# Packed last hidden chunk of the turned expert weights: storing, loading and splitting it in two parts instead of three, with recounted semaphores

A Trainium2 kernel in raw Bass, reviewed for correctness before it was run.

## The reference

~~~python
import numpy as np
import jax
import jax.numpy as jnp
def _softmax(x, axis=-1):
    return jax.nn.softmax(x, axis=axis)
def _gelu(x):
    return jax.nn.gelu(x, approximate=True)
def _silu(x):
    return jax.nn.silu(x)
def _sigmoid(x):
    return jax.nn.sigmoid(x)
def _layernorm(x, axis=-1, eps=1e-05):
    m = jnp.mean(x, axis=axis, keepdims=True)
    v = jnp.var(x, axis=axis, keepdims=True)
    return (x - m) / jnp.sqrt(v + eps)
def _scatter_add(tgt, idx, src, axis=0):
    return tgt.at[idx].add(src)
def _segment_sum(src, seg, n):
    return jax.ops.segment_sum(src, seg, n)
kernel_name = 'mk_xattn_ffn_d1_seqx_r4_22bbc0'
def setup_inputs(seed: int=0):
    np.random.seed(seed)
    _w = jnp.asarray
    def _rec_inputs():
        import jax
        import jax.numpy as jnp
        _rk = jax.random.key(seed)
        x = 0.0003765 + 1 * jax.random.normal(jax.random.fold_in(_rk, 1), (8, 256, 512), jnp.float32)
        _lenS = 256 - jax.random.randint(jax.random.fold_in(_rk, 7), (8,), 0, max(1, 256 // 4) + 1, jnp.int32)
        _lenS2 = 256 - jax.random.randint(jax.random.fold_in(_rk, 8), (8,), 0, max(1, 256 // 4) + 1, jnp.int32)
        _ctx_2048P = jax.random.normal(jax.random.fold_in(_rk, 11), (8, 16, 512), jnp.float32)
        _ctx_2048c = jax.random.dirichlet(jax.random.fold_in(_rk, 511), 0.3 * jnp.ones((16,), jnp.float32), (8, 256))
        _ctx_2048t = jnp.einsum('bsk,bkd->bsd', _ctx_2048c, _ctx_2048P)
        _ctx_2048t = _ctx_2048t * jax.lax.rsqrt(jnp.mean(jnp.square(_ctx_2048t)) + 1e-12) * 0.953939
        ctx_2048 = -0.000292821 + 1.00034 * (_ctx_2048t + 0.3 * jax.random.normal(jax.random.fold_in(_rk, 611), (8, 256, 512), jnp.float32))
        return (x, ctx_2048)
    x, ctx_2048 = _rec_inputs()
    def _L0_xattn_setup():
        import jax, jax.numpy as jnp
        import numpy as np
        key = jax.random.key(seed)
        k1, k2, k3, k4, k5 = jax.random.split(key, 5)
        B, D_MODEL, L = (2, 256, 512)
        HEAD_DIM = 8
        H = D_MODEL // HEAD_DIM
        return {'k': jax.random.normal(k1, (B, D_MODEL, L), dtype=jnp.float32), 'v': jax.random.normal(k2, (B, D_MODEL, L), dtype=jnp.float32), 'q': jax.random.normal(k3, (B, D_MODEL, L), dtype=jnp.float32), 'ssm_kernel': jax.random.normal(k4, (H, L), dtype=jnp.float32), 'D': jax.random.normal(k5, (H,), dtype=jnp.float32), 'head_dim': HEAD_DIM}
    _L0_xattn_all = _L0_xattn_setup()
    _L0_xattn_in = {k: v for k, v in _L0_xattn_all.items() if k in ('ssm_kernel', 'D')}
    del _L0_xattn_all
    def _L0_ffn_setup():
        import jax, jax.numpy as jnp
        import numpy as np
        B, S, DIM = (2, 512, 512)
        E, K = (8, 2)
        H = DIM * 4 // 3
        key = jax.random.key(seed)
        ks = jax.random.split(key, 8)
        s = 0.02
        x = jax.random.normal(ks[0], (B, S, DIM), dtype=jnp.float32)
        sw1 = jax.random.normal(ks[1], (H, DIM), dtype=jnp.float32) * s
        sw2 = jax.random.normal(ks[2], (DIM, H), dtype=jnp.float32) * s
        sw3 = jax.random.normal(ks[3], (H, DIM), dtype=jnp.float32) * s
        ew1 = jax.random.normal(ks[4], (E, H, DIM), dtype=jnp.float32) * s
        ew2 = jax.random.normal(ks[5], (E, DIM, H), dtype=jnp.float32) * s
        ew3 = jax.random.normal(ks[6], (E, H, DIM), dtype=jnp.float32) * s
        wr = jax.random.normal(ks[7], (E, DIM), dtype=jnp.float32) * s
        return {'x': x, 'sw1': sw1, 'sw2': sw2, 'sw3': sw3, 'ew1': ew1, 'ew2': ew2, 'ew3': ew3, 'wr': wr}
    _L0_ffn_all = _L0_ffn_setup()
    _L0_ffn_in = {k: v for k, v in _L0_ffn_all.items() if k in ('sw1', 'sw2', 'sw3', 'ew1', 'ew2', 'ew3', 'wr')}
    del _L0_ffn_all
    return {'x': x, 'ctx_2048': ctx_2048, 'L0_xattn_ssm_kernel': _L0_xattn_in['ssm_kernel'], 'L0_xattn_D': _L0_xattn_in['D'], 'L0_ffn_sw1': _L0_ffn_in['sw1'], 'L0_ffn_sw2': _L0_ffn_in['sw2'], 'L0_ffn_sw3': _L0_ffn_in['sw3'], 'L0_ffn_ew1': _L0_ffn_in['ew1'], 'L0_ffn_ew2': _L0_ffn_in['ew2'], 'L0_ffn_ew3': _L0_ffn_in['ew3'], 'L0_ffn_wr': _L0_ffn_in['wr']}
def reference(x, ctx_2048, L0_xattn_ssm_kernel, L0_xattn_D, L0_ffn_sw1, L0_ffn_sw2, L0_ffn_sw3, L0_ffn_ew1, L0_ffn_ew2, L0_ffn_ew3, L0_ffn_wr):
    import jax
    import jax.numpy as jnp
    def _L0_xattn_ref(k, v, q, ssm_kernel, D, head_dim):
        import jax, jax.numpy as jnp
        import numpy as np
        B, HD, L = k.shape
        H = HD // head_dim
        fft_size = 2 * L
        k_ = k.reshape(B, H, head_dim, L)
        v_ = v.reshape(B, H, head_dim, L)
        q_ = q.reshape(B, H, head_dim, L)
        kv = jnp.einsum('bhil,bhjl->bijhl', k_, v_)
        kv_f = jnp.fft.rfft(kv, n=fft_size)
        kernel_f = jnp.fft.rfft(ssm_kernel, n=fft_size)
        y = jnp.fft.irfft(kv_f * kernel_f, n=fft_size)[..., :L]
        out = y + kv * D[None, None, None, :, None]
        out = jnp.einsum('bijhl,bhil->bjhl', out, q_)
        out = jnp.transpose(out, (0, 2, 1, 3)).reshape(B, H * head_dim, L)
        return out.astype(k.dtype)
    def _L0_ffn_ref(x, sw1, sw2, sw3, ew1, ew2, ew3, wr):
        import jax, jax.numpy as jnp
        import numpy as np
        B, S, DIM = (2, 512, 512)
        E, K = (8, 2)
        H = DIM * 4 // 3
        shared = jax.nn.silu(x @ sw1.T) * (x @ sw3.T) @ sw2.T
        logits = x @ wr.T
        probs = jax.nn.softmax(logits, axis=-1)
        top_p, top_i = jax.lax.top_k(probs, K)
        top_p = top_p / jnp.sum(top_p, axis=-1, keepdims=True)
        gates = jnp.sum(jax.nn.one_hot(top_i, E, dtype=x.dtype) * top_p[..., None], axis=-2)
        u = jnp.einsum('bsd,ehd->bseh', x, ew1)
        v = jnp.einsum('bsd,ehd->bseh', x, ew3)
        h = jax.nn.silu(u) * v
        eo = jnp.einsum('bseh,edh->bsed', h, ew2)
        return shared + jnp.einsum('bsed,bse->bsd', eo, gates)
    x = x + _L0_xattn_ref(ctx_2048, ctx_2048, _layernorm(x, axis=-1), L0_xattn_ssm_kernel, L0_xattn_D, 8)
    x = x + _L0_ffn_ref(_layernorm(x, axis=-1), L0_ffn_sw1, L0_ffn_sw2, L0_ffn_sw3, L0_ffn_ew1, L0_ffn_ew2, L0_ffn_ew3, L0_ffn_wr)
    return x
_drawn_inputs = setup_inputs
def setup_inputs(seed=0):
    import zlib
    import numpy as np
    out = dict(_drawn_inputs(seed))
    spreads = {}
    factors = {'L0_ffn_sw1': 8.0,
     'L0_ffn_sw2': 8.0,
     'L0_ffn_sw3': 8.0,
     'L0_ffn_ew1': 8.0,
     'L0_ffn_ew2': 8.0,
     'L0_ffn_ew3': 8.0,
     'L0_ffn_wr': 8.0}
    for name, (base, spread) in spreads.items():
        noise = np.random.default_rng([zlib.crc32(name.encode()), seed]).standard_normal(out[name].shape)
        drawn = base * np.exp(spread * noise) if base else spread * noise
        out[name] = jnp.asarray(drawn.astype(out[name].dtype))
    for name, factor in factors.items():
        out[name] = (out[name] * factor).astype(out[name].dtype)
    return out
~~~

## The kernel before

This version passed the check below.

Parts that the change does not touch are left out, as marked.

~~~python
from contextlib import ExitStack
import concourse.bass as bass
from concourse import mybir
F32 = mybir.dt.float32
F32R = mybir.dt.float32r
I32 = mybir.dt.int32
ALU = mybir.AluOpType
ACT = mybir.ActivationFunctionType
AX = mybir.AxisListType
P = 128
BATCH, CH, L = 8, 256, 512
HD = 8
HEADS = CH // HD
LB = L // P
TOK = BATCH * CH
TILES = TOK // P
HT = BATCH * HD
HH = HD // 2
OWN = BATCH * 2 * HH * HH
PAIRS = OWN + BATCH * HH * HH
EXPERTS = 8
HID = L * 4 // 3
NC = -(-HID // P)
TB = TOK // 512
TOPK = 2
ST = 256
STEPS = (TOK * TOPK + EXPERTS * (ST - 1)) // ST
SLOTS = STEPS * ST
BLOCKS = 3 * NC
HC = NC // 2
TURNED = EXPERTS * NC
KROW = P + L
EPS = 1e-5
def positive(value):
    return not isinstance(value, int) or value > 0
def rows_of(c):
    return min(P, HID - c * P)
W1_AT = 64
PICKED_STEP = 12
MIN_STEPS = TOK * TOPK // ST
TOKENS_AFTER = (1, 3)
def build(nc, x, ctx_in, ssm_kernel, d_skip, sw1, sw2, sw3, ew1, ew2, ew3, wr, out):
    kpad = nc.dram_tensor("kpad", (HEADS, KROW), F32, kind="Internal").ap()
    yn_dram = nc.dram_tensor("yn_rows", (TOK, L), F32, kind="Internal").ap()
    slot_entries = nc.dram_tensor("slot_entries", (SLOTS, 2), F32, kind="Internal").ap()
    turned_dram = nc.dram_tensor("turned_weights", (TURNED, P, 3 * L), F32, kind="Internal").ap()
    result_dram = nc.dram_tensor("result_by_slot", (SLOTS, L), F32, kind="Internal").ap()
    base = 16512
    place = {"at": base}
    def sb(name, shape, dt=F32, at=None):
# ... lines 51 to 53 left out
        if at is None:
            at = place["at"]
            place["at"] = at + (size + 31) // 32 * 32
        return nc.alloc_sbuf_tensor_at(name, shape, dt, offset=at)
    acc = sb("acc", [P, TILES, L])
    x_hi = sb("x_hi", [P, LB, TOK], F32R)
    x_lo = sb("x_lo", [P, LB, TOK], F32R)
    stage = place["at"]
    w1_hi = sb("w1_hi", [P, NC, LB, P], F32R)
    w1_lo = sb("w1_lo", [P, NC, LB, P], F32R)
    w3_hi = sb("w3_hi", [P, NC, LB, P], F32R)
    w3_lo = sb("w3_lo", [P, NC, LB, P], F32R)
# ... lines 66 to 157 left out
    with ExitStack() as stack:
        def sem(name):
            return stack.enter_context(nc.semaphore(name))
        banks = [stack.enter_context(nc.psum_tensor(f"bank{i}", [P, 512], F32)) for i in range(8)]
# ... lines 162 to 189 left out
        entries_written = sem("entries_written"); entries_in = sem("entries_in"); ids_copied = sem("ids_copied")
        w_in = [sem(f"w_in{i}") for i in range(2)]
        tokens_in = [sem(f"tokens_in{i}") for i in range(2)]
        nat_in = [sem(f"nat_in{i}") for i in range(2)]
        turned_copied = sem("turned_copied")
        turned_stored = [sem(f"turned_stored{i}") for i in range(2)]
        tokens_turned = sem("tokens_turned"); tokens_hi_ready = sem("tokens_hi_ready")
        tokens_lo_ready = sem("tokens_lo_ready")
        w_turned = sem("w_turned"); w_hi_ready = sem("w_hi_ready"); w_lo_ready = sem("w_lo_ready")
        u_done = sem("u_done"); v_done = sem("v_done"); silu_ready = sem("silu_ready")
        hidden_ready = sem("hidden_ready")
# ... lines 201 to 206 left out
        x_heads = x.rearrange("b (t s j) l -> t s b j l", s=2, j=HD)
        c_heads = ctx_in.rearrange("b (t s j) l -> t s b j l", s=2, j=HD)
        out_heads = out.rearrange("b (t s j) l -> t s b j l", s=2, j=HD)
        def split3(hi_a, lo_a, hi_b, lo_b):
            return ((hi_a, hi_b), (hi_a, lo_b), (lo_a, hi_b))
        def unit_no(step, c):
            return TB * NC + step * NC + c
        results = result_dram.rearrange("(k i p) l -> k p i l", i=ST // P, p=P)
        def split_with(k, c):
            return (k, NC - 1) if c == 1 else (k + 1, c - 2)
        def tokens_with(k, c, p):
            return (k + 1, TOKENS_AFTER.index(c - 1), 1 - p) if c - 1 in TOKENS_AFTER else None
        def weight_block(c, m, src, w1, w3, w2):
            rows = rows_of(c)
            if m < 2:
                src = src.rearrange("p (k c) -> p k c", c=P)
                if c == NC - 1:
                    cols = (slice(W1_AT, W1_AT + rows), slice(0, W1_AT))[m]
                    return w1[:, c, :, cols], src[:, :, 0:(rows, W1_AT)[m]]
                return (w1, w3)[m][:, c, :, :], src
            return w2[0:rows, c, :], src[0:rows, :]
        block = stack.enter_context(nc.Block())
        @block.sync
        def _(sp):
            sp.dma_start(krows[:, P:KROW], ssm_kernel).then_inc(kern_in, 16)
            sp.dma_start(d_col[:, :], d_skip.rearrange("(h o) -> h o", o=1)).then_inc(kern_in, 16)
            def load_tile(t, p):
                if not (isinstance(t, int) and t < 2):
                    used = sp.to_reg(t - 1)
                    sp.wait_ge(xn_ready, used)
                    sp.wait_ge(c_reversed, used)
                for s in range(2):
                    sp.dma_start(acc[s * HT:(s + 1) * HT, bass.ds(t, 1), :].rearrange("p o l -> p (o l)"),
                                 x_heads[bass.ds(t, 1), s, :, :, :].rearrange("o b j l -> (o b) j l")
                                 ).then_inc(x_in[p], 16)
                    sp.dma_start(c_raw[s * HT:(s + 1) * HT, p, :],
                                 c_heads[bass.ds(t, 1), s, :, :, :].rearrange("o b j l -> (o b) j l")
                                 ).then_inc(c_in[p], 16)
            def load_table(t, s):
# ... lines 246 to 251 left out
            def load_nat(q, e, c):
                w1, w3, w2 = (sw1, sw3, sw2) if e is None else (
                    w[bass.ds(e, 1), :, :].rearrange("o r c -> (o r) c") for w in (ew1, ew3, ew2))
                rows, slot_no = rows_of(c), c % 2
                if not (isinstance(q, int) and q < 2):
                    used = 3 * q - 3
                    sp.wait_ge(w_turned, used if isinstance(q, int) else sp.to_reg(used))
                for raw, w in ((w1_nat, w1), (w3_nat, w3)):
                    sp.dma_start(raw[0:rows, slot_no, :], w[c * P:c * P + rows, :]).then_inc(nat_in[slot_no], 16)
                sp.dma_start(w2_nat[:, slot_no, :, 0:rows],
                             w2[:, c * P:c * P + rows].rearrange("(d p) h -> p d h", p=P)
                             ).then_inc(nat_in[slot_no], 16)
            def store_turned(q, c):
                done = 3 * q + 3
                sp.wait_ge(turned_copied, done if isinstance(q, int) else sp.to_reg(done))
                sp.dma_start(turned_dram[bass.ds(q, 1), :, :].rearrange("o p l -> (o p) l"),
                             turned[:, c % 2, :]).then_inc(turned_stored[c % 2], 16)
            def store_yn(t):
                done = t + 1 if isinstance(t, int) else sp.to_reg(t + 1)
                sp.wait_ge(yn_ready, done)
                sp.dma_start(yn_dram.rearrange("(t p) l -> t p l", p=P)[bass.ds(t, 1), :, :
                                                                       ].rearrange("o p l -> (o p) l"),
                             yn[:, :]).then_inc(yn_stored, 16)
            load_tile(0, 0)
            load_tile(1, 1)
            sp.dma_start(wr_rows[:, :], wr).then_inc(wr_in, 16)
            sp.wait_ge(kern_skip, 1)
            sp.wait_ge(zeroed, 2)
            sp.dma_start(kpad, krows[:, :]).then_inc(kpad_written, 16)
# ... lines 281 to 289 left out
            def ahead(t, p, e):
                load = [(NC * e + HC * p + (i - 4), e - 1 if HC * p + i < 4 else e, (HC * p + i - 4) % NC)
                        for i in range(HC)]
                store = [(NC * e + HC * p + (i - 2 * HC), (HC * p + i) % NC) for i in range(HC)]
                tiles = not (isinstance(t, int) and t >= TILES)
                def load_chunk_ahead(i):
                    q, expert, c = load[i]
                    shared = isinstance(q, int) and q >= TURNED
                    load_nat(q, None if shared else expert, c)
# ... lines 299 to 313 left out
            ahead(3, 1, 1)
            with sp.Fori(2, TILES // 2) as half:
                for p in range(2):
                    ahead(2 * half + p, p, half)
            ahead(TILES, 0, EXPERTS)
            ahead(TILES + 1, 1, EXPERTS)
            store_yn(TILES - 1)
            for c in range(2, NC):
                load_nat(TURNED + c, None, c)
            sp.wait_ge(zeros_ready, 2)
            for k in range(MIN_STEPS, STEPS):
                sp.dma_start(results[k, :, :, :].rearrange("p i l -> p i l"),
                             w_raw[:, 0, 0:ST // P * L].rearrange("p (i l) -> p i l", l=L)
                             ).then_inc(results_cleared, 16)
            sp.wait_ge(entries_written, 16 * TOPK * TILES)
            sp.dma_start(entries[:, :, :], slot_entries.rearrange("(c p) o -> p c o", p=P),
                         allow_slow_non_contiguous=True).then_inc(entries_in, 16)
            def store_result(step, slot_no):
                copied = 4 * TB + 2 * step + 2
                sp.wait_ge(out_read, copied if isinstance(copied, int) else sp.to_reg(copied))
                sp.dma_start(results[bass.ds(step, 1), :, :, :].rearrange("o p i l -> (o p) i l"),
                             result[:, slot_no, :, :]).then_inc(result_stored[slot_no], 16)
            def load_step(step, back):
                expert = sp.value_load(expert_of_step[0:1, bass.ds(step, 1)], min_val=0, max_val=EXPERTS - 1)
                for c in range(NC):
                    split = BLOCKS * step + (BLOCKS + 3 * c - 3)
                    sp.wait_ge(w_lo_ready, split if isinstance(step, int) else sp.to_reg(split))
                    sp.dma_start(w_raw[:, c % 2, :],
                                 turned_dram.rearrange("(e c) p l -> e c p l", c=NC)[bass.ds(expert, 1), c, :, :
                                                                                    ].rearrange("o p l -> (o p) l")
                                 ).then_inc(w_in[c % 2], 16)
                    if c == 2 and back is not None:
                        store_result(step - 2, back)
            sp.wait_ge(results_cleared, 16 * (STEPS - MIN_STEPS))
            load_step(0, None)
            load_step(1, None)
            load_step(2, 0)
            with sp.Fori(1, (STEPS - 1) // 2) as half:
                load_step(2 * half + 1, 1)
                load_step(2 * half + 2, 0)
            with sp.Fori(0, TILES // 4) as quarter:
                added = sp.to_reg(quarter * (16 * TOPK) + 16 * TOPK)
                for i in range(4):
                    sp.wait_ge(results_added[i], added)
                    t = 4 * quarter + i
                    for s in range(2):
                        sp.dma_start(out_heads[bass.ds(t, 1), s, :, :, :].rearrange("o b j l -> (o b) j l"),
                                     acc[s * HT:(s + 1) * HT, bass.ds(t, 1), :].rearrange("p o l -> p (o l)")
                                     ).then_inc(out_written, 16)
            for i in range(2):
# ... lines 364 to 366 left out
        def _(pool):
# ... lines 368 to 396 left out
            def split_table(g, s):
# ... lines 398 to 400 left out
                nc.gpsimd.tensor_tensor(t_lo[:, s, :], t_raw[:, s, :], t_hi[:, s, :].bitcast(F32),
                                        ALU.subtract).then_inc(t_lo_ready, 1)
            def product(g, s, p, k, tile):
                if k == 0:
# ... lines 405 to 416 left out
            def split_odd(g, s, k):
                pool.wait_ge(kv_hi_ready, g * LB + (k + 1))
                nc.gpsimd.tensor_tensor(kv_lo[:, s, k, :], kv[:, k, :], kv_hi[:, s, k, :].bitcast(F32),
                                        ALU.subtract).then_inc(kv_lo_odd, 1)
            ln_tail(1, 0)
            for k in range(LB):
# ... lines 423 to 448 left out
                    split_table(2 * s + 2, 0)
                    product(2 * s + 2, 0, 1 - p, 3, s + 1)
                    split_odd(2 * s + 2, 0, 3)
            step(0, 0)
            step(1, 1)
            with pool.Fori(1, TILES // 2 - 1) as half:
                step(2 * half, 0)
                step(2 * half + 1, 1)
            step(TILES - 2, 0)
            step(TILES - 1, 1)
            ln_tail(2 * TILES, 1)
            for i in range(2):
                pool.wait_ge(turned_stored[i], 16 * (TURNED // 2))
            pool.wait_ge(w_turned, 3 * (TURNED + NC))
            nc.gpsimd.memset(w_raw[:, 0, 0:ST // P * L], 0.0).then_inc(zeros_ready, 1)
            pool.wait_ge(route_ready, 6)
            pool.wait_ge(entries_cleared, 16)
            with pool.Fori(0, TILES) as t:
                nc.gpsimd.tensor_copy(route_now[:, :], route[:, bass.ds(t, 1), :].rearrange("p o r -> p (o r)")
                                      ).then_inc(route_copied, 1)
                nc.gpsimd.tensor_copy(entry_now[:, :, :], entry[:, bass.ds(t, 1), :, :].rearrange("p o r e -> p (o r) e")
                                      ).then_inc(route_copied, 1)
                copied, free = pool.to_reg(2 * t + 2), pool.to_reg(t * (16 * TOPK) + 16)
                for r in range(TOPK):
                    pool.wait_ge(route_ready, 6)
# ... lines 474 to 524 left out
        def _(act):
            def reverse_ctx(t, p, use):
                act.wait_ge(c_in[p], use)
                if not (isinstance(t, int) and t < 1):
                    act.wait_ge(c_turned, t)
                nc.scalar.activation(c_rev[:, :], c_raw[:, p, ::-1], ACT.Copy).then_inc(c_reversed, 1)
            def normalise_x(t, p, n):
                act.wait_ge(shift_ready, n)
                if not (isinstance(t, int) and t < 2):
                    act.wait_ge(q_turned, t - 1)
                nc.scalar.activation(xn[:, p:p + 1, :], acc[:, bass.ds(t, 1), :], ACT.Identity, bias=shift[:, 0:1],
                                     scale=rstd[:, 0:1]).then_inc(xn_ready, 1)
            def round_table(g, s, use):
                act.wait_ge(t_in[s], use)
                if not (isinstance(g, int) and g < 2):
                    act.wait_ge(conv_done, LB * (g - 1))
                nc.scalar.activation(t_hi[:, s, :], t_raw[:, s, :], ACT.Copy).then_inc(t_hi_ready, 1)
            def copy_turned(h, p, j):
                i, m = j // 3, j % 3
                n = (BLOCKS * h) + (BLOCKS // 2 * p + j)
                act.wait_ge(w_turned, n + 1)
                if m == 0 and not (isinstance(h, int) and NC * h + HC * p + i < 2):
                    act.wait_ge(turned_stored[(HC * p + i) % 2], 16 * (HC * h) + 16 * ((HC * p + i) // 2))
                nc.scalar.activation(turned[:, (HC * p + i) % 2, m * L:(m + 1) * L], turn_ps[(p + j) % 2][:, :], ACT.Copy
                                     ).then_inc(turned_copied, 1)
            def round_product(g, s, k):
                act.wait_ge(kv_ready, g * LB + (k + 1))
                if k == 0 and not (isinstance(g, int) and g < 2):
                    act.wait_ge(conv_done, LB * (g - 1))
                nc.scalar.activation(kv_hi[:, s, k, :], kv[:, k, :], ACT.Copy).then_inc(kv_hi_ready, 1)
            def keep_q(t, p):
                act.wait_ge(q_turned, t + 1)
                if not (isinstance(t, int) and t < 2):
                    act.wait_ge(scaled_ready, 2 * LB * (t - 1))
                nc.scalar.activation(qT[:, p, :, :].rearrange("p k c -> p (k c)"), qc_ps[:, :], ACT.Copy
                                     ).then_inc(qT_ready, 1)
            def keep_c(t, p):
                act.wait_ge(c_turned, t + 1)
                if not (isinstance(t, int) and t < 2):
                    act.wait_ge(kv_ready, 2 * LB * (t - 1))
                nc.scalar.activation(cT[:, p, :, :].rearrange("p k c -> p (k c)"), qc_ps[:, :], ACT.Copy
                                     ).then_inc(cT_ready, 1)
            def normalise_y(t, n):
                act.wait_ge(shift_ready, n)
                if not (isinstance(t, int) and t < 1):
                    act.wait_ge(yn_turned, t)
                    act.wait_ge(yn_stored, 16 * t)
                nc.scalar.activation(yn[:, :].unsqueeze(1), acc[:, bass.ds(t, 1), :], ACT.Identity,
                                     bias=shift[:, 1:2], scale=rstd[:, 1:2]).then_inc(yn_ready, 1)
            def round_x(t):
                act.wait_ge(yn_turned, t + 1)
                nc.scalar.activation(x_hi[:, :, bass.ds(t * P, P)], y_ps[:, :].rearrange("p (k c) -> p k c", c=P),
                                     ACT.Copy).then_inc(x_hi_ready, 1)
            reverse_ctx(0, 0, 32)
            keep_c(0, 0)
# ... lines 580 to 623 left out
            step(1, 1, 0)
            with act.Fori(1, TILES // 2 - 1) as half:
                step(2 * half, 0, half)
                step(2 * half + 1, 1, half)
            step(TILES - 2, 0, TILES // 2 - 1)
            step(TILES - 1, 1, TILES // 2 - 1)
            act.wait_ge(wr_turned, 1)
            nc.scalar.activation(wr_hi[:, :, :], wr_ps[:, 0:LB * EXPERTS].rearrange("p (k e) -> p k e", e=EXPERTS),
                                 ACT.Copy).then_inc(wr_hi_ready, 1)
            normalise_y(TILES - 1, 2 * TILES)
            round_x(TILES - 1)
            for c in range(NC):
                if c == NC - 1:
                    act.wait_ge(yn_stored, 16 * TILES)
                for m in range(3):
                    n = 3 * c + m
                    act.wait_ge(w_turned, 3 * TURNED + n + 1)
                    dst, src = weight_block(c, m, shared_ps[n % 4][:, :], w1_hi, w3_hi, w2_hi)
                    nc.scalar.activation(dst, src, ACT.Copy).then_inc(w_hi_ready, 1)
            def round_weights(step, c, m):
                if m == 0:
                    act.wait_ge(w_in[c % 2], (16 * HC) * step + 16 * (c // 2 + 1))
                dst, src = weight_block(c, m, w_raw[:, c % 2, m * L:(m + 1) * L], w1_hi, w3_hi, w2_hi)
                nc.scalar.activation(dst, src, ACT.Copy).then_inc(w_hi_ready, 1)
            def round_tokens(step, i, p):
                act.wait_ge(tokens_turned, 2 * step + (i + 1))
                nc.scalar.activation(step_hi[p][:, :, i * P:(i + 1) * P],
                                     w_ps[i][:, :].rearrange("p (k c) -> p k c", c=P), ACT.Copy
                                     ).then_inc(tokens_hi_ready, 1)
            for tb in range(TB):
                act.wait_ge(logits_done, tb + 1)
                nc.scalar.activation(logitsT[:, tb, :], banks[tb][0:EXPERTS, :], ACT.Copy).then_inc(logitsT_ready, 1)
            act.wait_ge(route_steps, 3)
            nc.scalar.activation(probs[:, :, :], logits[:, :, :], ACT.Exp).then_inc(exp_ready, 1)
            def unit(n, c, width, split=None, tokens=None):
                rows = rows_of(c)
                act.wait_ge(u_done, n + 1)
                if positive(n):
                    act.wait_ge(hidden_ready, n)
                u_rows = slice(W1_AT, W1_AT + rows) if c == NC - 1 else slice(0, rows)
                nc.scalar.activation(silu_u[0:rows, 0:width], u_ps[u_rows, 0:width], ACT.Silu).then_inc(silu_ready, 1)
                if split:
                    round_weights(*split, 0)
                    round_weights(*split, 1)
                act.wait_ge(hidden_ready, n + 1)
                nc.scalar.activation(h_hi[0:rows, c % 2, 0:width], hidden[0:rows, 0:width], ACT.Copy
                                     ).then_inc(h_hi_ready, 1)
                if split:
                    round_weights(*split, 2)
                if tokens:
                    round_tokens(*tokens)
            def keep_result(step, p):
                for i in range(ST // P):
# ... lines 677 to 679 left out
                    nc.scalar.activation(result[:, p, i:i + 1, :], out_ps[2 * p + i][:, :].unsqueeze(1), ACT.Copy,
                                         scale=entries[:, bass.ds(step * (ST // P) + i, 1), 1]).then_inc(out_read, 1)
            unit(0, 0, 512)
            with act.Fori(0, TB - 1) as tb:
# ... lines 684 to 712 left out
        def _(dve):
            dve.wait_ge(kern_in, 32)
            nc.vector.tensor_tensor(krows[:, P:P + 1], krows[:, P:P + 1], d_col[:, :], ALU.add).then_inc(kern_skip, 1)
            def statistics(src, k):
                nc.vector.bn_stats(stats[:, k, :], src).then_inc(ln_steps, 1)
            def aggregate(n, k):
                stats_done = 4 * n - 3 if isinstance(n, int) else dve.to_reg(4 * n - 3)
# ... lines 720 to 737 left out
            def split_block(g, s, k):
                if k % 2 == 0:
                    dve.wait_ge(kv_hi_ready, g * LB + (k + 1))
                    nc.vector.tensor_tensor(kv_lo[:, s, k, :], kv[:, k, :], kv_hi[:, s, k, :].bitcast(F32),
                                            ALU.subtract).then_inc(kv_lo_even, 1)
            def scale(g, s, p, k, tile):
                n = g * LB + (k + 1)
# ... lines 745 to 770 left out
            def add_residual(t):
                dve.wait_ge(attn_turned, t + 1)
                nc.vector.tensor_tensor(acc[:, bass.ds(t, 1), :], y_ps[:, :].unsqueeze(1),
                                        acc[:, bass.ds(t, 1), :], ALU.add).then_inc(acc_written, 1)
            def statistics_y(t):
                dve.wait_ge(kern_in, 32)
# ... lines 777 to 832 left out
            step(1, 1, 0)
            with dve.Fori(1, TILES // 2 - 1) as half:
                step(2 * half, 0, half)
                step(2 * half + 1, 1, half)
            step(TILES - 2, 0, TILES // 2 - 1)
            step(TILES - 1, 1, TILES // 2 - 1)
            contract(2 * TILES - 1, 1, 1, 3, TILES - 1)
            add_residual(TILES - 1)
            statistics_y(TILES - 1)
            aggregate(2 * TILES, 1)
            finish_moments(2 * TILES, 1)
            dve.wait_ge(wr_hi_ready, 1)
            nc.vector.tensor_tensor(wr_lo[:, :, :], wr_ps[:, 0:LB * EXPERTS].rearrange("p (k e) -> p k e", e=EXPERTS),
                                    wr_hi[:, :, :].bitcast(F32), ALU.subtract).then_inc(wr_lo_ready, 1)
            split_x(TILES - 1)
            def low_part(c, m, src):
                hi = weight_block(c, m, src, w1_hi, w3_hi, w2_hi)[0]
                dst, src = weight_block(c, m, src, w1_lo, w3_lo, w2_lo)
                nc.vector.tensor_tensor(dst, src, hi.bitcast(F32), ALU.subtract).then_inc(w_lo_ready, 1)
            def split_weights(step, c, m):
                dve.wait_ge(w_hi_ready, BLOCKS * step + (BLOCKS + 3 * c + m + 1))
                low_part(c, m, w_raw[:, c % 2, m * L:(m + 1) * L])
            def split_tokens(step, i, p):
                dve.wait_ge(tokens_hi_ready, 2 * step + (i + 1))
                mine = slice(i * P, (i + 1) * P)
                nc.vector.tensor_tensor(step_lo[p][:, :, mine], w_ps[i][:, :].rearrange("p (k c) -> p k c", c=P),
                                        step_hi[p][:, :, mine].bitcast(F32), ALU.subtract).then_inc(tokens_lo_ready, 1)
            for c in range(NC):
                for m in range(3):
                    dve.wait_ge(w_hi_ready, 3 * c + m + 1)
                    low_part(c, m, shared_ps[(3 * c + m) % 4][:, :])
            by_tile = [P, TILES, EXPERTS]
            pairwise = [P, TILES, EXPERTS, EXPERTS]
            top, total, inverse = (per_tile[:, i, :] for i in range(3))
# ... lines 867 to 875 left out
            chained(nc.vector.tensor_tensor(logits[:, :, :], logits[:, :, :], top.unsqueeze(2).broadcast_to(by_tile),
                                            ALU.subtract))
            dve.wait_ge(exp_ready, 1)
            chained(nc.vector.tensor_reduce(total, probs[:, :, :], AX.X, ALU.add))
# ... lines 880 to 921 left out
            def all_slots():
# ... lines 923 to 940 left out
                nc.vector.tensor_tensor(entry[:, :, :, 1].rearrange("p t r -> p r t"), gate[:, :, :],
                                        inverse.unsqueeze(1).broadcast_to([P, TOPK, TILES]), ALU.mult
                                        ).then_inc(route_ready, 1)
            def unit(n, c, width, split=None, tokens=None):
                rows = rows_of(c)
                if split:
# ... lines 947 to 958 left out
                nc.vector.tensor_tensor(h_lo[0:rows, c % 2, 0:width], hidden[0:rows, 0:width],
                                        h_hi[0:rows, c % 2, 0:width].bitcast(F32), ALU.subtract).then_inc(h_lo_ready, 1)
                if split:
                    split_weights(*split, 2)
                if tokens:
                    split_tokens(*tokens)
            def add_shared(tb):
                for i in range(4):
                    dve.wait_ge(out_done, 4 * tb + (i + 1))
                    tile = acc[:, bass.ds(4 * tb + i, 1), :]
                    nc.vector.tensor_tensor(tile, tile, out_ps[i][:, :].unsqueeze(1), ALU.add).then_inc(out_read, 1)
            dve.wait_ge(acc_written, TILES)
            dve.wait_ge(x_lo_ready, TILES)
# ... lines 972 to 998 left out
        def _(pe):
            pe.wait_ge(ident_ready, 1)
            def turn(dst, src, rows=P, cols=P, step=P, signal=None, count=LB):
                for k in range(count):
                    last = nc.tensor.transpose(dst[0:cols, k * step:k * step + rows], src(k), ident[0:rows, 0:rows])
# ... lines 1004 to 1013 left out
            def turn_block(h, p, j):
                i, m = j // 3, j % 3
                c = HC * p + i
                if m == 0:
                    pe.wait_ge(nat_in[c % 2], (48 * HC) * h + 48 * (c // 2 + 1))
                n = (BLOCKS * h) + (BLOCKS // 2 * p + j)
                if not (isinstance(n, int) and n < 2):
                    pe.wait_ge(turned_copied, n - 1)
                turn_weights(c, m, turn_ps[(p + j) % 2])
            def turn_weights(c, m, bank):
# ... lines 1024 to 1089 left out
            def turn_shared(n):
                c, m = n // 3, n % 3
                if m == 0:
                    pe.wait_ge(nat_in[c % 2], 48 * (TURNED // 2 + c // 2 + 1))
                if n >= 4:
                    pe.wait_ge(w_lo_ready, n - 3)
                turn_weights(c, m, shared_ps[n % 4])
            def logits_of(tb):
# ... lines 1098 to 1108 left out
            turn_attn(TILES - 1, 1)
            pe.wait_ge(turned_copied, 3 * TURNED)
            turn_shared(0)
            turn_shared(1)
# ... lines 1113 to 1122 left out
            logits_of(3)
            for n in range(9, BLOCKS):
                turn_shared(n)
            pe.wait_ge(w_lo_ready, BLOCKS)
            for t in range(TILES):
                if t % 4 == 0:
# ... lines 1129 to 1132 left out
            last.then_inc(logits_turned, 1)
            def count_picks():
                pe.wait_ge(route_steps, PICKED_STEP)
                pe.wait_ge(masks_ready, 5)
                picks = picked[:, :, :].rearrange("p t e -> p (t e)")
                nc.tensor.matmul(router_ps[:, 256:384], earlier[:, :], picks, start=True, stop=True)
                nc.tensor.matmul(router_ps[:, 384:512], ones[:, :], picks, start=True, stop=True).then_inc(counted, 1)
            def up(n, c, which, x_cols, width, w_ready):
                rows = rows_of(c)
                if c == NC - 1:
                    if which:
                        return
                    rows, w_ready = W1_AT + rows, w_ready + 1
                bank = (u_ps, v_ps)[which]
                read = n - 1 if which and c == 0 else n
                if isinstance(w_ready, int) and not isinstance(read, int):
                    read = pe.to_reg(read)
                pe.wait_ge(w_lo_ready, w_ready)
                if positive(read):
                    pe.wait_ge((hidden_ready if which or c == 0 else silu_ready), read)
                w_hi, w_lo = ((w1_hi, w1_lo), (w3_hi, w3_lo))[which]
                for k in range(LB):
                    passes = split3(w_hi[:, c, k, 0:rows], w_lo[:, c, k, 0:rows], *x_cols(k))
                    for i, (stationary, moving) in enumerate(passes):
                        last = nc.tensor.matmul(bank[0:rows, 0:width], stationary, moving,
                                                start=(k == 0 and i == 0), stop=(k == LB - 1 and i == 2))
                        if c == NC - 1 and k == LB - 1 and i == 1:
                            last.then_inc(v_done, 1)
                last.then_inc((u_done, v_done)[which], 1)
            def down(n, c, w_ready, out_banks, read):
                rows = rows_of(c)
                pe.wait_ge(h_lo_ready, n + 1)
                pe.wait_ge(w_lo_ready, w_ready)
                for i, bank in enumerate(out_banks):
                    if c == 0 and positive(read(i)):
                        pe.wait_ge(out_read, read(i))
                    mine = slice(i * P, (i + 1) * P)
                    passes = split3(h_hi[0:rows, c % 2, mine], h_lo[0:rows, c % 2, mine],
                                    w2_hi[0:rows, c, :], w2_lo[0:rows, c, :])
                    for j, (stationary, moving) in enumerate(passes):
                        last = nc.tensor.matmul(bank[:, :], stationary, moving,
                                                start=(c == 0 and j == 0), stop=(c == NC - 1 and j == 2))
                    if c == NC - 1:
                        last.then_inc(out_done, 1)
            def shared_up(n, tb, c, which):
                cols = bass.ds(tb * 512, 512)
                up(n, c, which, lambda k: (x_hi[:, k, cols], x_lo[:, k, cols]), 512, 3 * c + which + 1)
            def shared_down(n, tb, c):
                down(n, c, 3 * c + 3, out_ps, lambda i: 4 * tb + (i - 3))
            def step_up(k, c, which, p):
                if c == 0 and which == order(0)[0]:
                    pe.wait_ge(tokens_lo_ready, 2 * k + 2)
                up(unit_no(k, c), c, which, lambda b: (step_hi[p][:, b, :], step_lo[p][:, b, :]), ST,
                   BLOCKS * k + (BLOCKS + 3 * c + which + 1))
            def step_down(k, c, p):
                first = isinstance(k, int) and k == 0
                down(unit_no(k, c), c, BLOCKS * k + (BLOCKS + 3 * c + 3), out_ps[2 * p:2 * p + 2],
                     lambda i: 4 * TB if first else 4 * TB + 2 * k - 2)
            def order(c):
                return (1, 0) if c % NC == 0 else (0, 1)
            shared_up(0, 0, 0, 0)
            shared_up(0, 0, 0, 1)
            def shared_block(tb, counting=False):
                for c in range(1, NC + 1):
                    for which in order(c):
                        shared_up(tb * NC + c, tb if c < NC else tb + 1, c % NC, which)
                    shared_down(tb * NC + (c - 1), tb, c - 1)
                    if counting and c == 1:
                        count_picks()
# ... lines 1202 to 1205 left out
            for c in range(1, NC + 1):
                for which in order(c):
                    if c < NC:
                        shared_up(tb * NC + c, tb, c, which)
                    else:
                        step_up(0, 0, which, 0)
                shared_down(tb * NC + (c - 1), tb, c - 1)
                if c - 1 in TOKENS_AFTER:
                    turn_tokens(0, TOKENS_AFTER.index(c - 1), 0, 16 * (ST // P))
            def step(k, p, fills):
                for c in range(1, NC + 1):
                    for which in order(c):
                        if c < NC:
                            step_up(k, c, which, p)
# ... lines 1220 to 1235 left out
_INS = ["x", "ctx_2048", "L0_xattn_ssm_kernel", "L0_xattn_D", "L0_ffn_sw1", "L0_ffn_sw2", "L0_ffn_sw3",
        "L0_ffn_ew1", "L0_ffn_ew2", "L0_ffn_ew3", "L0_ffn_wr"]
def kernel(**inputs):
# ... lines 1239 to 1244 left out
    for name in _INS:
        a = _np.ascontiguousarray(inputs[name])
        arrays[f"in_{name}_dram"] = a
        args.append(nc.dram_tensor(f"in_{name}_dram", a.shape, _mybir.dt.from_np(a.dtype), kind="ExternalInput").ap())
    out = nc.dram_tensor("out_0_dram", (BATCH, CH, L), _mybir.dt.float32, kind="ExternalOutput").ap()
# ... lines 1250 to 1253 left out
~~~

## The change

The last hidden chunk has only 42 rows, and its w1 and w3 columns already share one stationary block in `w1_hi`/`w1_lo`. The change packs them in that layout when the turned expert weights leave PSUM. The DRAM store and the per-step load of that chunk then move one 512-column block and 42 rows of w2 instead of three full blocks. Rounding and low-part subtraction handle the packed block in one instruction each, so a step has 17 weight parts instead of 18, and all waits are recounted through `PARTS`, `part_no`, `turned_parts` and `turned_before`.

~~~diff
--- before.py
+++ after.py
@@ -26,12 +26,15 @@
 ST = 256
 STEPS = (TOK * TOPK + EXPERTS * (ST - 1)) // ST
 SLOTS = STEPS * ST
 BLOCKS = 3 * NC
+PARTS = BLOCKS - 1
 HC = NC // 2
 TURNED = EXPERTS * NC
 KROW = P + L
 EPS = 1e-5
+def part_no(c, m):
+    return 3 * c + m - (c == NC - 1 and m > 0)
 def positive(value):
     return not isinstance(value, int) or value > 0
 def rows_of(c):
     return min(P, HID - c * P)
@@ -215,8 +218,14 @@
         def split_with(k, c):
             return (k, NC - 1) if c == 1 else (k + 1, c - 2)
         def tokens_with(k, c, p):
             return (k + 1, TOKENS_AFTER.index(c - 1), 1 - p) if c - 1 in TOKENS_AFTER else None
+        def turned_parts(c):
+            if c < NC - 1:
+                return ((slice(0, P), slice(0, 3 * L)),)
+            return ((slice(0, P), slice(0, L)), (slice(0, rows_of(c)), slice(L, 2 * L)))
+        def turned_before(i, experts, c):
+            return (16 * HC + 16 * i) * experts + 16 * (c // 2)
         def weight_block(c, m, src, w1, w3, w2):
             rows = rows_of(c)
             if m < 2:
                 src = src.rearrange("p (k c) -> p k c", c=P)
@@ -224,8 +233,14 @@
                     cols = (slice(W1_AT, W1_AT + rows), slice(0, W1_AT))[m]
                     return w1[:, c, :, cols], src[:, :, 0:(rows, W1_AT)[m]]
                 return (w1, w3)[m][:, c, :, :], src
             return w2[0:rows, c, :], src[0:rows, :]
+        def loaded_block(c, m, w1, w3, w2):
+            if c < NC - 1:
+                return weight_block(c, m, w_raw[:, c % 2, m * L:(m + 1) * L], w1, w3, w2)
+            if m == 0:
+                return w1[:, c, :, :], w_raw[:, c % 2, 0:L].rearrange("p (k c) -> p k c", c=P)
+            return w2[0:rows_of(c), c, :], w_raw[0:rows_of(c), c % 2, L:2 * L]
         block = stack.enter_context(nc.Block())
         @block.sync
         def _(sp):
             sp.dma_start(krows[:, P:KROW], ssm_kernel).then_inc(kern_in, 16)
@@ -263,10 +278,11 @@
                              ).then_inc(nat_in[slot_no], 16)
             def store_turned(q, c):
                 done = 3 * q + 3
                 sp.wait_ge(turned_copied, done if isinstance(q, int) else sp.to_reg(done))
-                sp.dma_start(turned_dram[bass.ds(q, 1), :, :].rearrange("o p l -> (o p) l"),
-                             turned[:, c % 2, :]).then_inc(turned_stored[c % 2], 16)
+                rows = turned_dram[bass.ds(q, 1), :, :].rearrange("o p l -> (o p) l")
+                for part, columns in turned_parts(c):
+                    sp.dma_start(rows[part, columns], turned[part, c % 2, columns]).then_inc(turned_stored[c % 2], 16)
             def store_yn(t):
                 done = t + 1 if isinstance(t, int) else sp.to_reg(t + 1)
                 sp.wait_ge(yn_ready, done)
                 sp.dma_start(yn_dram.rearrange("(t p) l -> t p l", p=P)[bass.ds(t, 1), :, :
@@ -335,14 +351,14 @@
                              result[:, slot_no, :, :]).then_inc(result_stored[slot_no], 16)
             def load_step(step, back):
                 expert = sp.value_load(expert_of_step[0:1, bass.ds(step, 1)], min_val=0, max_val=EXPERTS - 1)
                 for c in range(NC):
-                    split = BLOCKS * step + (BLOCKS + 3 * c - 3)
+                    split = PARTS * step + (BLOCKS + (3 * c - 3 if c >= 2 else 2 * c - 2))
                     sp.wait_ge(w_lo_ready, split if isinstance(step, int) else sp.to_reg(split))
-                    sp.dma_start(w_raw[:, c % 2, :],
-                                 turned_dram.rearrange("(e c) p l -> e c p l", c=NC)[bass.ds(expert, 1), c, :, :
-                                                                                    ].rearrange("o p l -> (o p) l")
-                                 ).then_inc(w_in[c % 2], 16)
+                    rows = turned_dram.rearrange("(e c) p l -> e c p l", c=NC)[bass.ds(expert, 1), c, :, :
+                                                                               ].rearrange("o p l -> (o p) l")
+                    for part, columns in turned_parts(c):
+                        sp.dma_start(w_raw[part, c % 2, columns], rows[part, columns]).then_inc(w_in[c % 2], 16)
                     if c == 2 and back is not None:
                         store_result(step - 2, back)
             sp.wait_ge(results_cleared, 16 * (STEPS - MIN_STEPS))
             load_step(0, None)
@@ -457,9 +473,9 @@
             step(TILES - 2, 0)
             step(TILES - 1, 1)
             ln_tail(2 * TILES, 1)
             for i in range(2):
-                pool.wait_ge(turned_stored[i], 16 * (TURNED // 2))
+                pool.wait_ge(turned_stored[i], turned_before(i, EXPERTS, 0))
             pool.wait_ge(w_turned, 3 * (TURNED + NC))
             nc.gpsimd.memset(w_raw[:, 0, 0:ST // P * L], 0.0).then_inc(zeros_ready, 1)
             pool.wait_ge(route_ready, 6)
             pool.wait_ge(entries_cleared, 16)
@@ -540,14 +556,21 @@
                     act.wait_ge(conv_done, LB * (g - 1))
                 nc.scalar.activation(t_hi[:, s, :], t_raw[:, s, :], ACT.Copy).then_inc(t_hi_ready, 1)
             def copy_turned(h, p, j):
                 i, m = j // 3, j % 3
+                c = HC * p + i
                 n = (BLOCKS * h) + (BLOCKS // 2 * p + j)
                 act.wait_ge(w_turned, n + 1)
                 if m == 0 and not (isinstance(h, int) and NC * h + HC * p + i < 2):
-                    act.wait_ge(turned_stored[(HC * p + i) % 2], 16 * (HC * h) + 16 * ((HC * p + i) // 2))
-                nc.scalar.activation(turned[:, (HC * p + i) % 2, m * L:(m + 1) * L], turn_ps[(p + j) % 2][:, :], ACT.Copy
-                                     ).then_inc(turned_copied, 1)
+                    act.wait_ge(turned_stored[c % 2], turned_before(c % 2, h, c))
+                dst, src = turned[:, c % 2, m * L:(m + 1) * L], turn_ps[(p + j) % 2][:, :]
+                if c == NC - 1 and m < 2:
+                    half = (slice(W1_AT, P), slice(0, W1_AT))[m]
+                    dst = turned[:, 1, 0:L].rearrange("p (k c) -> p k c", c=P)[:, :, half]
+                    src = src.rearrange("p (k c) -> p k c", c=P)[:, :, 0:W1_AT]
+                elif c == NC - 1:
+                    dst, src = turned[0:rows_of(c), 1, L:2 * L], src[0:rows_of(c), :]
+                nc.scalar.activation(dst, src, ACT.Copy).then_inc(turned_copied, 1)
             def round_product(g, s, k):
                 act.wait_ge(kv_ready, g * LB + (k + 1))
                 if k == 0 and not (isinstance(g, int) and g < 2):
                     act.wait_ge(conv_done, LB * (g - 1))
@@ -641,10 +664,12 @@
                     dst, src = weight_block(c, m, shared_ps[n % 4][:, :], w1_hi, w3_hi, w2_hi)
                     nc.scalar.activation(dst, src, ACT.Copy).then_inc(w_hi_ready, 1)
             def round_weights(step, c, m):
                 if m == 0:
-                    act.wait_ge(w_in[c % 2], (16 * HC) * step + 16 * (c // 2 + 1))
-                dst, src = weight_block(c, m, w_raw[:, c % 2, m * L:(m + 1) * L], w1_hi, w3_hi, w2_hi)
+                    act.wait_ge(w_in[c % 2], turned_before(c % 2, step, c) + 16 * len(turned_parts(c)))
+                if c == NC - 1 and m == 1:
+                    return
+                dst, src = loaded_block(c, m, w1_hi, w3_hi, w2_hi)
                 nc.scalar.activation(dst, src, ACT.Copy).then_inc(w_hi_ready, 1)
             def round_tokens(step, i, p):
                 act.wait_ge(tokens_turned, 2 * step + (i + 1))
                 nc.scalar.activation(step_hi[p][:, :, i * P:(i + 1) * P],
@@ -849,10 +874,14 @@
                 hi = weight_block(c, m, src, w1_hi, w3_hi, w2_hi)[0]
                 dst, src = weight_block(c, m, src, w1_lo, w3_lo, w2_lo)
                 nc.vector.tensor_tensor(dst, src, hi.bitcast(F32), ALU.subtract).then_inc(w_lo_ready, 1)
             def split_weights(step, c, m):
-                dve.wait_ge(w_hi_ready, BLOCKS * step + (BLOCKS + 3 * c + m + 1))
-                low_part(c, m, w_raw[:, c % 2, m * L:(m + 1) * L])
+                if c == NC - 1 and m == 1:
+                    return
+                dve.wait_ge(w_hi_ready, PARTS * step + (BLOCKS + part_no(c, m) + 1))
+                hi = loaded_block(c, m, w1_hi, w3_hi, w2_hi)[0]
+                dst, src = loaded_block(c, m, w1_lo, w3_lo, w2_lo)
+                nc.vector.tensor_tensor(dst, src, hi.bitcast(F32), ALU.subtract).then_inc(w_lo_ready, 1)
             def split_tokens(step, i, p):
                 dve.wait_ge(tokens_hi_ready, 2 * step + (i + 1))
                 mine = slice(i * P, (i + 1) * P)
                 nc.vector.tensor_tensor(step_lo[p][:, :, mine], w_ps[i][:, :].rearrange("p (k c) -> p k c", c=P),
@@ -1141,9 +1170,9 @@
                 rows = rows_of(c)
                 if c == NC - 1:
                     if which:
                         return
-                    rows, w_ready = W1_AT + rows, w_ready + 1
+                    rows = W1_AT + rows
                 bank = (u_ps, v_ps)[which]
                 read = n - 1 if which and c == 0 else n
                 if isinstance(w_ready, int) and not isinstance(read, int):
                     read = pe.to_reg(read)
@@ -1175,19 +1204,19 @@
                     if c == NC - 1:
                         last.then_inc(out_done, 1)
             def shared_up(n, tb, c, which):
                 cols = bass.ds(tb * 512, 512)
-                up(n, c, which, lambda k: (x_hi[:, k, cols], x_lo[:, k, cols]), 512, 3 * c + which + 1)
+                up(n, c, which, lambda k: (x_hi[:, k, cols], x_lo[:, k, cols]), 512, 3 * c + (1 if c == NC - 1 else which) + 1)
             def shared_down(n, tb, c):
                 down(n, c, 3 * c + 3, out_ps, lambda i: 4 * tb + (i - 3))
             def step_up(k, c, which, p):
                 if c == 0 and which == order(0)[0]:
                     pe.wait_ge(tokens_lo_ready, 2 * k + 2)
                 up(unit_no(k, c), c, which, lambda b: (step_hi[p][:, b, :], step_lo[p][:, b, :]), ST,
-                   BLOCKS * k + (BLOCKS + 3 * c + which + 1))
+                   PARTS * k + (BLOCKS + part_no(c, which) + 1))
             def step_down(k, c, p):
                 first = isinstance(k, int) and k == 0
-                down(unit_no(k, c), c, BLOCKS * k + (BLOCKS + 3 * c + 3), out_ps[2 * p:2 * p + 2],
+                down(unit_no(k, c), c, PARTS * k + (BLOCKS + part_no(c, 2) + 1), out_ps[2 * p:2 * p + 2],
                      lambda i: 4 * TB if first else 4 * TB + 2 * k - 2)
             def order(c):
                 return (1, 0) if c % NC == 0 else (0, 1)
             shared_up(0, 0, 0, 0)
~~~

## The check

The check is the build for the chip, then a run in the instruction-level simulator with its race detector on. The run must end, and the outputs must be finite and agree with the reference within bounds. The ways it can end:

A. it passes
B. a data race: two accesses to the same memory (SBUF, PSUM or DRAM) that nothing orders, a PSUM bank conflict among them
C. a semaphore race: a wait that different increments can meet, or an increment or clear that is not ordered with a wait and can change what the wait sees
D. deadlock or hang: instructions wait on each other for ever, whether the build finds the cycle, the simulator stops, or the run times out
E. NaN or inf turns up in an output or on the way
F. wrong values: finite, but they differ from the reference by more than the check allows
G. a read of memory that was never written or still holds another tile's data, or an access out of bounds
H. the build refuses the kernel: no space, an operand or instruction that the hardware rules do not allow, or a check of the builder such as low-precision accumulation
I. the chip stops the program with an error

## The review, before the run

Constants: `NC`=6, `HC`=3, `rows_of(5)`=42, `BLOCKS`=18, `PARTS`=17, `STEPS`=23, 8 experts. Chunk 5 always uses slot 1.

**Packed layout.** `copy_turned` for c=5 writes `turned[:, 1, 0:L]` in two halves. m=0 fills columns 64:128 of each k block and m=1 fills 0:64, so all 512 columns are written before the store. m=2 writes `turned[0:42, 1, L:2*L]`. `store_turned`, `load_step` and `loaded_block` touch exactly those two regions, so the unwritten parts of `turned_dram` and the stale part of `w_raw` are never read. w3 sits at 0:42 and w1 at 64:106, as `weight_block` places them for the shared experts. The matmul reads `0:rows` with rows=106. Columns 42:64 hold leftovers, but they only reach output rows 42:64, which were unused before as well. The old copy already read the whole PSUM bank, so the 64-column read touches nothing new.

**`turned_stored`.** Slot 0 gets 3 DMAs per expert (48) and slot 1 gets 4 (64). `turned_before` gives 48h + 16(c//2) and 64h + 16(c//2). For slot 1 the waits before chunks 1, 3 and 5 are 64h, 64h+16 and 64h+32, which is exactly what has been stored earlier. Both chunk-5 DMAs must land before 64(h+1) is met. The next store on the slot cannot issue until that wait has passed, so no later increment can stand in. The pool waits for 384 and 512, the true totals, before the `w_raw` memset. `turned_copied` still rises three times per chunk.

**`w_in`.** `turned_before(...) + 16 * len(turned_parts(c))` gives 48s+16/32/48 on slot 0 and 64s+16/32/64 on slot 1. The DMA page of the Trainium skill says only the full increment shows that the data landed. The chunk-5 wait needs both DMAs in full.

**`w_hi_ready` / `w_lo_ready`.** The shared weights give 18. Each step then gives 15 + 2 = 17, because ACT and DVE both return for `c == NC - 1 and m == 1`. `part_no(5,0)`=15 and `part_no(5,2)`=16. `split_weights` therefore waits for 17s+34 and 17s+35 on chunk 5, both exact. `split_with` visits the weights in ascending order, (k,5) and then (k+1,0) to (k+1,4), so the totals identify the part.

**PE.** `step_up` for chunk 5 waits for 17k+34, and `step_down` waits for 17k+35. `shared_up` passes 17 for chunk 5, the same number the removed `w_ready + 1` gave. Chunks 0 to 4 keep `3*c + which + 1` inside the step.

**`w_raw` reuse.** The wait in `load_step` for c≥2 is 17s+18+3c-3, the end of chunk c-2. For c=0 it is 17s+16, the end of (s-1,4), and for c=1 it is 17s+18, the end of (s-1,5). The DVE subtraction follows the ACT rounding, so both readers are covered. No wait needs a later load, so no new cycle appears.

**`w1_hi`/`w1_lo` chunk 5.** The write is now a full 128 columns. It happens in unit (k+1,1), after `u_done` of that unit, and PE order puts that behind `up(k,5)` and `down(k,5)`. Only columns 106:128 are newly written, and no matmul reads them.

**Builder.** Slicing `rows[part, columns]` after a `bass.ds` and a merge repeats the `load_nat` pattern. Wait expressions keep the register-times-constant-plus-constant form. The strided ACT copies and 42-partition operands all start at partition 0.

**Numerics.** The same values are rounded and subtracted as before.

**Least trusted.** The left-out lines deserve the least trust: a forgotten wait there on `turned_stored`, `w_in` or `w_lo_ready` with an old count, or an overlay in columns 106:128. Nothing shown points to either. The extra dynamic DMA per `load_step` costs a little register room on the sync engine.

A 88%, B 4%, C 1%, D 2%, E 0.5%, F 1.5%, G 1%, H 1.5%, I 0.5%

Forecast: A

## The result

The version passed the check.

## Which parts matter

Each of these was run through the same check:

- the change without its part at lines 267 to 461 (from `sp.dma_start(turned_dram[bass.ds(q, 1), :, :].rearrange("o p l -> (o p`) of the kernel before: deadlocked ("DeadlockException: Deadlock detected! / simulate(): machine quiescent with 17 timeline(s) still parked — deadlock: /   core 0 I-1200: parked on SemWait { wait: SyncWait { sync_type: semaphore, id: 111, ant_name: Some("ln_steps"), wait_mode: sem_ge_reg, wait_value: None, wait_reg: Some("Pool_tmp_1197") }, receive_overhead_ns: 35 }")
- the change without its part at lines 544 to 549 (from `n = (BLOCKS * h) + (BLOCKS // 2 * p + j)`) of the kernel before: failed with a semaphore race ("SemaphoreRace: Activation (I-1904) waits for semaphore $163 turned_stored1 >= 48, which can be met by SP (I-233) (incremented it to 48) and also by SP (I-234) (incremented it to 64): on hardware the wait may pass after either.")
- the change without its part at lines 645 to 854 (from `act.wait_ge(w_in[c % 2], (16 * HC) * step + 16 * (c // 2 + 1))`) of the kernel before: failed with a semaphore race ("SemaphoreRace: Activation (I-2414) waits for semaphore $156 w_in1 >= 48, which can be met by SP (I-643) (incremented it to 48) and also by SP (I-648) (incremented it to 64): on hardware the wait may pass after either.")

## Why

The change holds because four things were altered together: the DMAs per chunk, the waits on those DMAs, the weight parts per step, and the layout that both ends share. Three runs with a part left out bear on the first two.

**Stores of the turned weights.** `turned_parts(c)` makes one DMA for chunks 0 to 4 and two for chunk 5. Slot 0 therefore gains 48 per expert and slot 1 gains 64. `turned_before` gives 48h + 16(c//2) for slot 0 and 64h + 16(c//2) for slot 1, which are exactly the totals of the earlier stores.

- **Old `copy_turned`, new stores.** Its wait for expert 1, chunk 1 is 48. Slot 1 then holds 16 and 32 from chunks 1 and 3, and 48 and 64 from the two halves of chunk 5. The run failed with a semaphore race on `turned_stored1 >= 48`, which increments to 48 and to 64 could both meet. The old copy would also leave the wrong layout in `turned`, but the race came first.
- **Old stores and loads, new waits elsewhere.** This run deadlocked. The message prints only one of 17 parked timelines, a Pool wait on `ln_steps`, so the root comes from counting. In code order, ACT reaches `copy_turned` for expert 1, chunk 1 and waits for 64, while the old stores of expert 0 give 48. The next store on slot 1 is that same chunk's store, and SP holds it until `turned_copied` covers the copy that ACT has not made. ACT waits for SP and SP waits for ACT.

**Loads of a step.** `round_weights` waits for `turned_before(c % 2, step, c) + 16 * len(turned_parts(c))`. For step 0, chunk 5 this is 32 + 32 = 64. With the old rounding and splitting code the wait there is 48, and the run reported `w_in1 >= 48` as met by increments to 48 and to 64. ACT could have rounded the chunk with one of its two DMAs still in flight.

**Parts per step.** ACT and DVE both return on `c == NC - 1 and m == 1`, so each step adds 17 to `w_hi_ready` and to `w_lo_ready` after the shared 18. `split_weights` waits for 17s + 18 + `part_no(c, m)` + 1. The PE waits in `step_up` and `step_down` use the same formula, and `load_step` uses 17s + 16 for c=0 and 17s + 18 for c=1. If the PE alone had kept 18 per step, its last `step_down` (k=22) would ask for 18·22 + 36 = 432 where the total is 18 + 17·23 = 409. It would never be met (not run).

**Layout.** `copy_turned` fills columns 64:128 and then 0:64 of each block, `turned_parts` moves exactly `0:L` and 42 rows of `L:2*L`, and `loaded_block` reads the same regions. Columns 106:128 of the packed block hold leftovers, but `rows = W1_AT + rows` stops the matmul at 106. Swapping the two column slices would swap w1 and w3 and give wrong values (not run).

**Not settled.** No run leaves out the PE hunks or the `load_step` wait alone, since the latter shares a part with the stores. The gain in time is not shown either.

## On a chip

By the Trainium skill's DMA page, a hardware-issued copy over 42 partitions uses 14 engines and the sequencer posts the other two increments at once, so only the full total of 64 per expert or step on slot 1 shows that both halves of chunk 5 have landed. The waits shown ask for that full total, but no chip run is shown.

## The review in hindsight

The review forecast A, and the version passed. The step that decided it was counting each slot's increments: "Slot 0 gets 3 DMAs per expert (48) and slot 1 gets 4 (64)", followed by "The chunk-5 wait needs both DMAs in full." Two runs with a part left out failed on exactly those two semaphores, with totals of 48 and 64 in the messages, and the deadlock of the third agrees with the same count.

It also closed the ambiguity question for `turned_stored` with "The next store on the slot cannot issue until that wait has passed, so no later increment can stand in." With the old waits kept, the second DMA of chunk 5 was itself such a later increment, and the race detector reported it.

The recount to 17 parts and the layout trace agree with the code and the pass, though no run isolates them. There is no real flaw to name.

## What to carry to other kernels

When one DMA becomes two on the same semaphore, recount every wait on that semaphore: a wait left at the old total may be met by either half, as the race detector reported in two runs here. When waits are raised without the extra increments, expect a deadlock, and do not take the one parked wait that the message prints for the cause. Write the totals per slot for the first trip and the second, because slots that carry different numbers of DMAs drift apart with every trip.
